# A change to a kernel

A Trainium2 kernel in raw Bass for eight cores. Each change is traced through the code before it is run; then its result is given, and at the end why.

## The inputs

From the reference program:

~~~python
kernel_name = 'mk_seq_postln_d1_jaxref_1024_9dcb24'
def setup_inputs(seed: int = 0):
    np.random.seed(seed)
    _w = jnp.asarray
    def _L0_attn_setup():
        import jax, jax.numpy as jnp
        import numpy as np
        B, S, D = (4, 2048, 1024)
        key = jax.random.key(seed)
        k1, k2 = jax.random.split(key)
        x = jax.random.normal(k1, (B, S, D), dtype=jnp.float32)
        W = jax.random.normal(k2, (2 * D, D), dtype=jnp.float32) * 0.02
        return {'x': x, 'W': W}
    _L0_attn_in = _L0_attn_setup()
    def _L0_ffn_setup():
        import jax, jax.numpy as jnp
        import numpy as np
        DIM = 1024
        def _reference_tuple_inner(x, W_r, W_k, W_v, mu_r, mu_k):
            B, T, C = x.shape
            x_prev = jnp.concatenate([jnp.zeros((B, 1, C), x.dtype), x[:, :-1, :]], axis=1)
            xr = mu_r * x + (1.0 - mu_r) * x_prev
            xk = mu_k * x + (1.0 - mu_k) * x_prev
            r = jax.nn.sigmoid(jnp.einsum('btc,dc->btd', xr, W_r))
            k = jnp.einsum('btc,dc->btd', xk, W_k)
            k_act = jnp.square(jax.nn.relu(k))
            out = r * jnp.einsum('btc,dc->btd', k_act, W_v)
            new_state = x[:, -1, :]
            return (out, new_state)
        key = jax.random.key(seed)
        ks = jax.random.split(key, 6)
        B, T, C = (8, 2048, DIM)
        x = jax.random.normal(ks[0], (B, T, C), dtype=jnp.float32)
        s = 1.0 / np.sqrt(C)
        W_r = jax.random.uniform(ks[1], (C, C), jnp.float32, -s, s)
        W_k = jax.random.uniform(ks[2], (C, C), jnp.float32, -s, s)
        W_v = jax.random.uniform(ks[3], (C, C), jnp.float32, -s, s)
        mu_r = jax.random.uniform(ks[4], (C,), jnp.float32)
        mu_k = jax.random.uniform(ks[5], (C,), jnp.float32)
        return {'x': x, 'W_r': W_r, 'W_k': W_k, 'W_v': W_v, 'mu_r': mu_r, 'mu_k': mu_k}
    _L0_ffn_in = _L0_ffn_setup()
    _d = {
        "L0_attn_x": _L0_attn_in["x"],
        "L0_attn_W": _L0_attn_in["W"],
        "L0_ffn_W_r": _L0_ffn_in["W_r"],
        "L0_ffn_W_k": _L0_ffn_in["W_k"],
        "L0_ffn_W_v": _L0_ffn_in["W_v"],
        "L0_ffn_mu_r": _L0_ffn_in["mu_r"],
        "L0_ffn_mu_k": _L0_ffn_in["mu_k"],
    }
    _x0 = _d["L0_attn_x"]
    _d["L0_attn_x"] = jax.random.normal(jax.random.fold_in(jax.random.key(seed), 1), (8, 2048, 1024), dtype=_x0.dtype)
    del _x0
    return _d
~~~

## The kernel

This version passes the check below. Parts that the changes do not touch are left out, as marked.

~~~python
import contextlib
import itertools
import numpy as np
import concourse.bass as bass
import concourse.mybir as mybir
from concourse.bass_utils import run_bass_kernel_spmd
F32 = mybir.dt.float32
BF16 = mybir.dt.bfloat16
AF = mybir.ActivationFunctionType
ALU = mybir.AluOpType
AX = mybir.AxisListType
S, D = 2048, 1024
NCH = D // 128
# ... lines 14 to 16 left out
KB = 1024
NST = 5
NROW = 6
STG_B = 513 * 4 + 12
ORDER = [15, 14, 13, 12, 11, 10, 9, 8, 7, 3, 6, 2, 5, 1, 4, 0]
POS = {q: p for p, q in enumerate(ORDER)}
def build_program():
    nc = bass.Bass("TRN2", target_bir_lowering=False)
    def din(name, shape):
        return nc.dram_tensor(name, shape, F32, kind="ExternalInput").ap()
# ... lines 27 to 34 left out
    x1t_d = nc.dram_tensor("x1t", [D, S + 128], F32, kind="Internal").ap()
    wc_d = nc.dram_tensor("wc", [3, 2, 7, 512, 512], BF16, kind="Internal").ap()
    ka_d = nc.dram_tensor("ka", [D, S], F32, kind="Internal").ap()
    r_d = nc.dram_tensor("r", [S, D], F32, kind="Internal").ap()
    def at(name, shape, dt, off):
        return nc.alloc_sbuf_tensor_at(name, shape, dt, offset=BASE + off, align_bytes=4).ap()
    def hilo(name, n, w, off):
        hi = at(name + "H", [128, n * w], BF16, off).rearrange("p (c w) -> p c w", w=w)
        lo = at(name + "L", [128, n * w], BF16, off + 2 * n * w).rearrange("p (c w) -> p c w", w=w)
        return hi, lo
    oA, oB, oC, oD, oE, oF, oG = 0, 32 * KB, 64 * KB, 96 * KB, 128 * KB, 160 * KB, 176 * KB
    oST = 192 * KB
    oX = oST + NST * STG_B
    oM = oX + 4 * KB
# ... lines 49 to 55 left out
    STG = [at(f"STG{i}", [128, 513], F32, oST + i * STG_B) for i in range(NST)]
    PROB = at("PROB", [128, 2048], F32, oD)
    PT = [at(f"PT{i}", [128, 1024], BF16, oD + 8 * KB + i * 2 * KB) for i in range(2)]
    Z = [at(f"Z{i}", [128, 1024], F32, oD + 12 * KB + i * 4 * KB) for i in range(2)]
# ... lines 60 to 65 left out
    def unit_out(u):
        return UO[oC + u % 2 * 14 * KB if u < 5 else oG if u < 7 else oF if u == 7 else oE]
# ... lines 68 to 70 left out
    WA = slots("WA", [oE, oE + 8 * KB, oG + 8 * KB, oF + 8 * KB, oF, oC, oG])
    WB = slots("WB", [oA, oA + 8 * KB, oB + 16 * KB, oA + 24 * KB, oA + 16 * KB, oB, oB + 8 * KB])
    W = [WA, WB, WA]
    AC = [[(seven(f"AC{b}{p}H", 256, o), seven(f"AC{b}{p}L", 256, o + 3584)) for p, o in enumerate(offs)]
          for b, offs in enumerate([[oC + 8 * KB, oC + 15 * KB, oC + 22 * KB, oD + 24 * KB],
                                    [oE + 16 * KB, oE + 23 * KB, oD + 10 * KB, oD + 17 * KB]])]
# ... lines 77 to 83 stand in the diff
    MASK = at("MASK", [128, 128], F32, oM + 512)
    MUR = at("MUR", [128, NCH], F32, oM + 1024)
    MUK = at("MUK", [128, NCH], F32, oM + 1056)
    NEGM = at("NEGM", [128, 1], F32, oM + 1088)
    MX4 = at("MX4", [128, 4], F32, oM + 1104)
# ... lines 89 to 91 left out
    BN = at("BN", [128, 12], F32, oM + 1152)
# ... lines 93 to 95 left out
    NEGH = at("NEGH", [128, 1], F32, oM + 1232)
    CONST0 = nc.alloc_sbuf_tensor_at("CONST0", [128, 1], F32, offset=BASE + oM + 1236, align_bytes=4)
    nc.const_aps.register(F32, 0.0, CONST0.ap())
    NM = [at(f"NM{i}", [128, 1], F32, oM + 1240 + 4 * i) for i in range(2)]
# ... lines 100 to 105 stand in the diff
    def sem(name):
        return stack.enter_context(nc.semaphore(name))
    ld_c = sem("ld_c")
    ld_st = [sem(f"ld_st{i}") for i in range(NST)]
    ld_z, st_x1, st_xt = ([sem(f"{n}{i}") for i in range(2)] for n in ("ld_z", "st_x1", "st_xt"))
# ... lines 111 to 117 stand in the diff
    v_step, v_st, v_p, v_pt = sem("v_step"), sem("v_st"), sem("v_p"), sem("v_pt")
    v_negm, v_z, v_var, v_x1 = sem("v_negm"), sem("v_z"), sem("v_var"), sem("v_x1")
    v_ut, v_w, v_mx, v_ac = sem("v_ut"), sem("v_w"), sem("v_mx"), sem("v_ac")
    v_c = {k: sem(f"v_c{k}") for k in (11, 22, 21, 12)}
# ... lines 122 to 131 stand in the diff
    def ws(d, h, cc, w):
        c = slice(h * 512, (h + 1) * 512)
        return "st", d[cc * 128:(cc + 1) * 128, c], w[0][:, cc, c], w[1][:, cc, c]
    CH = []
    N = {}
    def add(name, items):
        N[name] = (len(CH), len(CH) + len(items))
# ... lines 139 to 160 left out
    add("xq1b", [xs(1, cc, XQ[1]) for cc in range(4, 8)])
    unit(10)
    unit(11)
# ... lines 164 to 169 stand in the diff
    def half(name, a, b):
        return N[name][0] + a, N[name][0] + b
    CASTS = {15: half("xq2", 0, 4), 14: half("xq2", 4, 8), 12: N["xq1a"], 11: N["xq1b"],
# ... lines 173 to 175 left out
    MIXES = {ORDER[8 + x]: x for x in range(4)}
# ... lines 177 to 204 left out
    def tokens(n):
        return (3 - n % 8 // 2) * 512
    PROD = {1: (2, 0), 2: (0, 1), 3: (6, 2), 4: (1, 6), 5: (3, 3), 6: (4, 4), 7: (5, 5)}
# ... lines 208 to 215 stand in the diff
        elif k in (6, 7, 5):
            wait(v_u[{6: 2, 7: 3, 5: 4}[k]], n + 1)
        else:
            wait(v_c[{2: 11, 4: 21, 3: 12}[k]], n + 1)
    def summed(g):
        return 8 * (g // 4) + (3, 4, 7, 8)[g % 4]
    def tp(x):
        return TP[0] if x < 4 else TP[1 + x % 2]
    def su(x):
        return SU[0] if x < 4 else SU[x % 2]
    def pair_free(wait, x):
        if x >= 6:
            wait(v_ac, 2 * (x - 1))
        elif x >= 4:
            wait(pe_pv, first(4) + 2)
        elif x > 0:
            wait(v_ac, 2 * x)
    def sync_program(sy):
        def store_unit(u):
            sy.wait_ge(v_w, u + 1)
            o, p = unit_out(u), u % 4
            for h in range(2):
# ... lines 238 to 257 stand in the diff
                    load(n)
                return
            pair_free(sy.wait_ge, x)
            b, p = x // 4 - 8, x % 4
            t0 = (3 - b) * 512
            for e, c in enumerate((p + 4, p)):
                sy.dma_start(out=tp(x)[:, e * 512:(e + 1) * 512],
                             in_=ka_d[c * 128:(c + 1) * 128, t0:t0 + 512]).then_inc(ld_t[x % 2], 16)
        def store_out(o):
            b, (i, j, u) = o // 8, QUARTERS[o % 8]
            t0 = tokens(2 * b) + i * 256
            if b < 4:
# ... lines 270 to 280 stand in the diff
        def load_rows(g):
            if g >= NROW:
# ... lines 283 to 290 stand in the diff
        def store_rows(g):
            t = row0(g)
            if g < 15:
                sy.wait_ge(a_y, g + 1)
                sy.dma_start(out=y_d[t:t + 128, :], in_=X1[g % NROW]).then_inc(st_y[g % NROW], 16)
                return
            for h in range(2):
                c = slice(h * 512, (h + 1) * 512)
                sy.wait_ge(v_y, h + 1)
                sy.dma_start(out=y_d[t:t + 128, c], in_=X1[g % NROW][:, c]).then_inc(st_y[g % NROW], 16)
        for n in range(12):
            load(n)
        sy.dma_start(out=IDN, in_=ident_d).then_inc(ld_c, 16)
        sy.dma_start(out=MASK, in_=mask_d).then_inc(ld_c, 16)
        sy.dma_start(out=MUR, in_=mur_d).then_inc(ld_c, 16)
        sy.dma_start(out=MUK, in_=muk_d).then_inc(ld_c, 16)
# ... lines 307 to 317 left out
        sy.wait_ge(pe_pv, first(8) + 3)
        load_slot(0, 5, ld_w[0])
        load_unit(2)
        load_unit(3)
        for i in range(2):
            sy.wait_ge(st_xt[i], 16 * (POS[7] + 1))
        load_unit(4)
# ... lines 325 to 380 stand in the diff
            sy.wait_ge(st_y[i], 16 * ((16 - i + NROW - 1) // NROW + (1 if i == 15 % NROW else 0)))
    def gpsimd_program(gp):
        done = [0]
        def step(ins):
            ins.then_inc(g_step, 1)
            done[0] += 1
            gp.wait_ge(g_step, done[0])
        def load_z(q):
            gp.dma_start(out=Z[POS[q] % 2], in_=xtok_d[q * 128:(q + 1) * 128, :]).then_inc(ld_z[POS[q] % 2], 16)
        def rstd(m):
            if 16 <= m < 31:
                gp.wait_ge(a_sq, m - 15)
                if m >= 18:
                    gp.wait_ge(a_y, m - 17)
                step(gp.tensor_scalar(VE[m % 2], SQ[m % 2], 1.0 / D, EPS, op0=ALU.mult, op1=ALU.add))
            else:
                gp.wait_ge(v_var, m + 1 if m < 16 else 17)
            gp.tensor_tensor(RS[m % 2], VE[m % 2], NEGH, op=ALU.pow).then_inc(g_rs, 1)
# ... lines 399 to 411 stand in the diff
            else:
                gp.wait_ge(ld_t[x % 2], 32 * ((x - 32) // 2 + 1))
            if x < 5:
                if x > 0:
                    gp.wait_ge(v_ac, 2 * x)
                else:
                    gp.wait_ge(v_w, 12)
            elif x == 5:
                gp.wait_ge(pe_t, t_p(0, 0) + 1)
            else:
                gp.wait_ge(v_ac, 2 * (x - 1))
            a12, a22, a11, a21 = (tp(x)[:, k * 256:(k + 1) * 256] for k in range(4))
            s1, s2, s3, s4 = (su(x)[:, k * 256:(k + 1) * 256] for k in range(4))
            step(gp.tensor_tensor(s1, a21, a22, op=ALU.add))
            gp.tensor_tensor(s3, a11, a21, op=ALU.subtract)
            step(gp.tensor_tensor(s2, s1, a11, op=ALU.subtract))
            gp.tensor_tensor(s4, a12, s2, op=ALU.subtract).then_inc(g_s, 1)
        adds = [0]
        def residual(b, k):
            i, j, u = QUARTERS[k]
            g = 4 * (b - 8) + 2 * u + 1 - i
            c = slice(j * 512, (j + 1) * 512)
            gp.wait_ge(ld_x1[g % NROW], 16 * (g // NROW + 1))
            adds[0] += 1
            gp.wait_ge(v_rm, adds[0])
            gp.tensor_tensor(X1[g % NROW][:, c], X1[g % NROW][:, c], RR[g % NROW][:, c], op=ALU.add).then_inc(g_add, 1)
# ... lines 438 to 440 left out
        for i in range(2):
            dst = x1t_d[i * 512:(i + 1) * 512, 0:128].rearrange("(c p) s -> p c s", p=128)
            gp.dma_start(out=dst, in_=ZERO.rearrange("p (c s) -> p c s", s=128)).then_inc(st_zero, 16)
        gp.wait_ge(v_init, 1)
        gp.wait_ge(pe_p, 64)
        load_z(15)
        load_z(14)
        for m, q in enumerate(ORDER):
            x = MIXES[after(q)] if after(q) in MIXES else None
# ... lines 450 to 461 stand in the diff
                gp.wait_ge(a_xt, 2 * m + i + 1)
                dst = x1t_d[i * 512:(i + 1) * 512, (q + 1) * 128:(q + 2) * 128].rearrange("(c p) s -> p c s", p=128)
                gp.dma_start(out=dst, in_=XTS[i].rearrange("p (c s) -> p c s", s=128)).then_inc(st_xt[i], 16)
            if m < 14:
                gp.wait_ge(st_x1[m % 2], 16 * (m // 2 + 1))
# ... lines 467 to 510 stand in the diff
        def triple(out, a, b, at_first, at_last):
            te.matmul(out, a[0], b[0], start=at_first, stop=False)
            te.matmul(out, a[0], b[1], start=False, stop=False)
            return te.matmul(out, a[1], b[0], start=False, stop=at_last)
        def staged(n):
            te.wait_ge(v_st, plain(n))
        for cc in range(NCH):
# ... lines 518 to 596 left out
        def product(n, k):
            s, u, b = stage(n), n % 2, n // 2
            m, w = PROD[k]
            turn = 7 * n + ORDER_P.index(k)
            ps = bank(n, k)
            if k == 1 and n in (0, 8, 16):
                te.wait_ge(ld_w[s], 32 * (5 if s == 0 else 7))
            elif k == 6 and u == 0:
                te.wait_ge(v_ac, 8 * b + 8)
            elif k == 4 and n == 0:
                te.wait_ge(ld_wg, 32 * 2)
            if turn < 4:
# ... lines 609 to 616 stand in the diff
                    if k in (1, 2) and u == 0 and t == 0:
                        te.wait_ge(v_ac, 8 * b + 2 * p + 1)
                    if s == 0:
# ... lines 620 to 676 left out
    def vector_program(ve):
        done = [0]
        def step(ins):
            ins.then_inc(v_step, 1)
            done[0] += 1
            ve.wait_ge(v_step, done[0])
        def minus(out, high, full):
            return ve.scalar_tensor_tensor(out, high, -1.0, full, op0=ALU.mult, op1=ALU.add)
        def low_st(a, b):
# ... lines 686 to 692 stand in the diff
                ve.wait_ge(a_p, 4 * ss + j + 1)
                ps = PS[(ss % 2) * 4 + j]
                if kind == "K":
                    minus(K[tt][1][:, 4 * h + j, :], K[tt][0][:, 4 * h + j, :], ps).then_inc(v_p, 1)
                else:
                    c = slice(h * 512, (h + 1) * 512)
                    minus(V[tt][1][:, j, c], V[tt][0][:, j, c], ps).then_inc(v_p, 1)
        def flat(t, a, b):
# ... lines 701 to 712 stand in the diff
                ve.wait_ge(st_zero, 32)
            step(ve.tensor_tensor(UT[:, 0:512], b12, b11, op=ALU.subtract))
            ve.tensor_tensor(UT[:, 512:1024], b22, UT[:, 0:512], op=ALU.subtract).then_inc(v_ut, 1)
            for m, f in enumerate((b11, b21, b22)):
                ve.wait_ge(a_w, 5 * u + m + 1)
                minus(ol[:, m, :], oh[:, m, :], f)
            ve.wait_ge(v_ut, 2 * u + 1)
            ve.wait_ge(a_w, 5 * u + 4)
            step(minus(flat(ol, 3, 5), flat(oh, 3, 5), UT))
        def weight_2(u):
            b11, b12, b21, b22, oh, ol = unit_parts(u)
# ... lines 724 to 779 left out
        def variance(m, src, eps):
            for h in range(2):
                st = ve.bn_stats(BN[:, 6 * h:6 * h + 6], src[:, h * 512:(h + 1) * 512])
# ... lines 783 to 785 left out
        def normal(m, buf):
            ve.wait_ge(g_rs, m + 1)
            return ve.tensor_scalar(buf, buf, MV[m % 2][:, 0:1], RS[m % 2],
                                    op0=ALU.subtract, op1=ALU.mult)
        def attn_rows(q):
            m = POS[q]
            ve.wait_ge(ld_z[m % 2], 16 * (m // 2 + 1))
            ve.wait_ge(pe_pv, first(q) + G(q))
            z = Z[m % 2]
            ve.scalar_tensor_tensor(z[:, 0:512], PS[6], RZ[m % 2], z[:, 0:512],
                                    op0=ALU.mult, op1=ALU.add)
            ve.scalar_tensor_tensor(z[:, 512:1024], PS[7], RZ[m % 2], z[:, 512:1024],
                                    op0=ALU.mult, op1=ALU.add).then_inc(v_z, 1)
        def attn_stats(q):
# ... lines 800 to 811 stand in the diff
            ve.wait_ge(a_ac, 2 * x + 1)
            minus(flat(lo, 0, 3), flat(hi, 0, 3), tp(x)[:, 0:768]).then_inc(v_ac, 1)
# ... lines 814 to 819 stand in the diff
        for q in ORDER:
            prev, nxt = before(q), after(q)
            if prev is not None:
                attn_rows(prev)
# ... lines 824 to 850 left out
        def add_up(out, a, ps, count):
            ve.tensor_tensor(out, a, ps, op=ALU.add).then_inc(count, 1)
        def u2(n):
            ve.wait_ge(pe_m[6], n + 1)
            ve.wait_ge(a_u1, n + 1)
            if n > 0:
                ve.wait_ge(v_c[12], n)
            add_up(SN[1], SN[0], bank(n, 6), v_u[2])
        def u3(n):
            ve.wait_ge(pe_m[7], n + 1)
            ve.wait_ge(v_u[2], n + 1)
            if n > 0:
                ve.wait_ge(v_c[21], n)
            add_up(SN[2], SN[1], bank(n, 7), v_u[3])
        def u4(n):
            ve.wait_ge(v_u[3], n + 1)
            add_up(SN[1], SN[1], bank(n, 5), v_u[4])
        def quarter(b, k):
            i, j, u = QUARTERS[k]
            n, s, o = 2 * b + u, b // 4, 8 * b + k
# ... lines 871 to 974 stand in the diff
        quarter(11, 7)
        ve.wait_ge(ld_x1[15 % NROW], 16 * (15 // NROW + 1))
        ve.wait_ge(v_rm, 32)
        step(ve.tensor_tensor(x1[:, 512:1024], x1[:, 512:1024], rr[:, 512:1024], op=ALU.add))
        step(ve.bn_stats(BN[:, 6:12], x1[:, 512:1024]))
        step(ve.bn_aggr(MV[1], BN))
        ve.wait_ge(g_rs, 30)
        ve.tensor_scalar_add(VE[1], MV[1][:, 1:2], EPS).then_inc(v_var, 1)
        ve.wait_ge(g_rs, 32)
        for h in range(2):
            part = x1[:, h * 512:(h + 1) * 512]
            ve.tensor_scalar(part, part, MV[1][:, 0:1], RS[1], op0=ALU.subtract, op1=ALU.mult).then_inc(v_y, 1)
# ... lines 987 to 994 stand in the diff
                sc.wait_ge(pe_p, 4 * ss + j + 1)
                ps = PS[(ss % 2) * 4 + j]
                if kind == "K":
                    sc.copy(K[tt][0][:, 4 * h + j, :], ps).then_inc(a_p, 1)
                else:
                    sc.copy(V[tt][0][:, j, h * 512:(h + 1) * 512], ps).then_inc(a_p, 1)
        def flat(t, a, b):
            return t[:, a:b, :].rearrange("p m w -> p (m w)")
        def weight_unit(u):
            n = N[f"u{u}"][0]
            oh = unit_out(u)[0]
            if u == 8:
                sc.wait_ge(pe_s, first(12) + 4)
            elif u > 8 or u == 6:
                sc.wait_ge(st_w, 32 * u)
# ... lines 1010 to 1017 stand in the diff
        sc.wait_ge(v_init, 1)
        sc.copy(SM[0], NEGH)
# ... lines 1020 to 1060 left out
        def high_p_t(q, g):
            k, w = first(q) + g, wid(q, g)
            sc.wait_ge(pe_t, t_p(q, g) + 1)
            if k >= 2:
                sc.wait_ge(pe_pv, k - 1)
            sc.copy(PT[k % 2][:, 0:w], PS[4 + t_p(q, g) % 2][:, 0:w]).then_inc(a_pt, 1)
        def rows_t(q):
            for i in range(2):
                sc.wait_ge(pe_t, t_x(q, i) + 1)
# ... lines 1070 to 1075 stand in the diff
                sc.wait_ge(pe_pv, first(8) + 3)
            elif x == 4:
                sc.wait_ge(pe_s, 40)
            elif x == 6:
                sc.wait_ge(pe_pv, 40)
                for i in range(2):
                    sc.wait_ge(st_x1[i], 16 * 8)
                    sc.wait_ge(st_xt[i], 16 * 16)
            elif b >= 2 and p == 0:
                sc.wait_ge(pe_m[3], 2 * b - 2)
            if x < 32:
                sc.wait_ge(v_mx, 2 * x + 2)
            else:
                sc.wait_ge(ld_t[x % 2], 32 * ((x - 32) // 2 + 1))
            sc.copy(flat(AC[b % 2][p][0], 0, 3), tp(x)[:, 0:768]).then_inc(a_ac, 1)
        def high_sums(x):
            sc.wait_ge(g_s, x + 1)
            sc.copy(flat(AC[x // 4 % 2][x % 4][0], 3, 7), su(x)).then_inc(a_ac, 1)
# ... lines 1094 to 1099 stand in the diff
            prev, nxt = before(q), after(q)
            high_p_t(q, 0)
            if G(q) > 1:
# ... lines 1103 to 1105 left out
            if q == 8:
                sc.wait_ge(pe_s, first(8) + 3)
# ... lines 1108 to 1120 left out
            if prev is not None and q > 0:
                rows_t(prev)
            if q == 12:
                sc.wait_ge(pe_s, first(12) + 4)
# ... lines 1125 to 1131 stand in the diff
                sc.wait_ge(v_u[2], n)
            sc.copy(SN[0], bank(n, 1)).then_inc(a_u1, 1)
        def finish(b, k):
# ... lines 1135 to 1141 stand in the diff
                sc.activation(out=t, in_=t, func=AF.Square).then_inc(a_ka, 1)
            elif b < 8:
                sc.activation(out=t, in_=t, func=AF.Sigmoid).then_inc(a_sig, 1)
        def stats(m):
            g = m - 16
            x1 = X1[g % NROW]
            sc.wait_ge(g_add, summed(g))
            if g >= 2:
                sc.wait_ge(g_nb, g - 1)
            sc.activation(out=x1, in_=x1, func=AF.Identity, accum_out=SM[m % 2]).then_inc(a_sm, 1)
            sc.wait_ge(a_sm, g + 1)
            sc.activation(out=NM[m % 2], in_=SM[m % 2], func=AF.Identity, scale=-1.0 / D).then_inc(a_nm, 1)
            sc.wait_ge(a_nm, g + 1)
            sc.activation(out=RR[g % NROW], in_=x1, func=AF.Square, bias=NM[m % 2],
                          accum_out=SQ[m % 2]).then_inc(a_sq, 1)
        def rows(m):
            x1 = X1[(m - 16) % NROW]
# ... lines 1159 to 1198 stand in the diff
        blk.sync(sync_program)
        blk.gpsimd(gpsimd_program)
        blk.tensor(tensor_program)
# ... lines 1202 to 1223 left out
~~~

## The check

Each version is built for the chip and then run in the instruction-level simulator with its race detector on. The run must end, and the outputs must be finite and agree with the reference within bounds. A version can fail by a data race, a semaphore race, a deadlock, NaN or inf, wrong values, a read of memory that it has not written, or a refusal by the build. The simulator fills memory that was never written with NaN and refuses most reads of bytes that still belong to an earlier tile. The race detector takes semaphore waits and drains, with what follows from them, as order. Queue order serves between TensorE's matmuls and transposes, except in the row-tile case below; on another engine it does not order a compute instruction's write after an earlier compute instruction's read, whatever the distance. It also counts as data races, when nothing orders them, two engines on one PSUM bank and 32-partition quadrant, reads included; two matmuls from different row tiles of one tiling mode into one bank and quadrant; and two Pool instructions in which different Q7 cores both read or both write the same 16 partitions, the cores being counted from each operand's start partition. A wait on an engine's compute instruction covers its earlier compute instructions. Most reads of SBUF or PSUM bytes last written under another tensor's name are refused, padding included.

## Change 1, to the kernel above

~~~diff
--- before.py
+++ after.py
@@ -77,7 +77,7 @@
     TP = [at(f"TP{i}", [128, 1024], F32, o) for i, o in enumerate([oD + 4 * KB, oB + 24 * KB, oB + 28 * KB])]
     SU = [at(f"SU{i}", [128, 1024], F32, o) for i, o in enumerate([oX, oD])]
     SN = [at(f"SN{i}", [128, 512], F32, o) for i, o in enumerate([oE + 30 * KB, oC + 29 * KB, oD + 4 * KB])]
-    OUT = [at(f"OUT{i}", [128, 512], F32, o) for i, o in enumerate([oD + 6 * KB, oD + 8 * KB])]
+    OUT = [at(f"OUT{i}", [128, 512], F32, o) for i, o in enumerate([oD + 6 * KB, oD + 8 * KB, oST + 4 * STG_B])]
     RR = [at(f"RR{i}", [128, 1024], F32, oA + o * KB) for i, o in enumerate([0, 4, 24, 28, 8, 12])]
     X1 = [at(f"X1_{i}", [128, 1024], F32, o * KB) for i, o in enumerate([16, 20, 32, 36, 40, 44])]
     IDN = at("IDN", [128, 128], F32, oM)
@@ -100,6 +100,8 @@
     NB = [at(f"NB{i}", [128, 1], F32, oM + 1248 + 4 * i) for i in range(2)]
     SM = [at(f"SM{i}", [128, 1], F32, oM + 1256 + 4 * i) for i in range(2)]
     SQ = [at(f"SQ{i}", [128, 1], F32, oM + 1264 + 4 * i) for i in range(2)]
+    MUR1 = at("MUR1", [128, NCH], F32, oM + 1272)
+    MUK1 = at("MUK1", [128, NCH], F32, oM + 1304)
     ZERO = at("ZERO", [128, 512], F32, oX)
     PS = [nc.alloc_psum_tensor(f"ps{i}", [128, 512], F32).ap() for i in range(8)]
     stack = contextlib.ExitStack()
@@ -111,7 +113,8 @@
     st_zero, st_w = sem("st_zero"), sem("st_w")
     ld_w = [sem(f"ld_w{i}") for i in range(3)]
     ld_wg = sem("ld_wg")
-    ld_t, st_o = ([sem(f"{n}{i}") for i in range(2)] for n in ("ld_t", "st_o"))
+    ld_t = [sem(f"ld_t{i}") for i in range(2)]
+    st_o = [sem(f"st_o{i}") for i in range(3)]
     ld_r, ld_x1, st_y = ([sem(f"{n}{i}") for i in range(NROW)] for n in ("ld_r", "ld_x1", "st_y"))
     pe_p, pe_s, pe_t, pe_pv = sem("pe_p"), sem("pe_s"), sem("pe_t"), sem("pe_pv")
     pe_m = {m: sem(f"pe_m{m}") for m in range(1, 8)}
@@ -122,10 +125,10 @@
     v_u = {k: sem(f"v_u{k}") for k in (2, 3, 4)}
     v_rm, v_y, v_init = sem("v_rm"), sem("v_y"), sem("v_init")
     a_st, a_p, a_pt, a_exp, a_xt = sem("a_st"), sem("a_p"), sem("a_pt"), sem("a_exp"), sem("a_xt")
-    a_w, a_ac, a_u1, a_y = sem("a_w"), sem("a_ac"), sem("a_u1"), sem("a_y")
+    a_w, a_mx, a_ac, a_u1, a_y = sem("a_w"), sem("a_mx"), sem("a_ac"), sem("a_u1"), sem("a_y")
     a_re, a_ka, a_sig = sem("a_re"), sem("a_ka"), sem("a_sig")
     a_sm, a_nm, a_sq = sem("a_sm"), sem("a_nm"), sem("a_sq")
-    g_rs, g_nb, g_d, g_s, g_add = sem("g_rs"), sem("g_nb"), sem("g_d"), sem("g_s"), sem("g_add")
+    g_rs, g_nb, g_s, g_add = sem("g_rs"), sem("g_nb"), sem("g_s"), sem("g_add")
     g_step, g_zero = sem("g_step"), sem("g_zero")
     def xs(tt, cc, x):
         return "st", x0_d[cc * 128:(cc + 1) * 128, tt * 512:(tt + 1) * 512], x[0][:, cc, :], x[1][:, cc, :]
@@ -164,6 +167,15 @@
     add("xq0", [xs(0, cc, XQ[0]) for cc in range(NCH)])
     for x in range(32):
         mixed(x)
+    PLACE, NTH, OLD, last = [], [], [], {}
+    for n in range(len(CH)):
+        i = n % NST if n < N["m0"][0] else (n - N["m0"][0]) % 4
+        PLACE.append(i)
+        OLD.append(last.get(i))
+        NTH.append(1 if OLD[n] is None else NTH[OLD[n]] + 1)
+        last[i] = n
+    def landed(wait, n):
+        wait(ld_st[PLACE[n]], 16 * NTH[n])
     n_plain = list(itertools.accumulate(1 if c[0] == "st" else 0 for c in CH))
     def plain(n):
         return n_plain[n]
@@ -208,8 +220,13 @@
     ORDER_P = (1, 2, 6, 7, 5, 4, 3)
     QUARTERS = [(i, j, u) for u in range(2) for i, j in ((0, 0), (1, 1), (1, 0), (0, 1))]
     BANKS = (0, 1, 2, 3, 6, 7)
+    BANKS8 = (4, 5, 2, 3, 6, 7, 0, 1)
     def bank(n, k):
-        return PS[BANKS[(7 * n + ORDER_P.index(k)) % 6]]
+        t = 7 * n + ORDER_P.index(k)
+        return PS[BANKS[t % 6] if t < 14 else BANKS8[(t - 14) % 8]]
+    def kept(wait, n):
+        for i in range(3):
+            wait(st_o[i], 16 * ((n - i + 2) // 3))
     def product_read(wait, n, k):
         if k == 1:
             wait(a_u1, n + 1)
@@ -238,20 +255,22 @@
                 dst = wc_d[u // 4, h, :, p * 128:(p + 1) * 128, :].rearrange("m p w -> p m w")
                 sy.dma_start(out=dst, in_=o[h]).then_inc(st_w, 16)
         def load(n):
-            if n >= NST:
-                old = CH[n - NST]
+            if OLD[n] is not None:
+                old = CH[OLD[n]]
                 if old[0] == "st":
-                    sy.wait_ge(v_st, plain(n - NST))
+                    sy.wait_ge(v_st, plain(OLD[n]))
                 elif old[0] == "m":
                     sy.wait_ge(v_mx, old[2] + 1)
-                elif n - NST == N[f"u{old[2]}"][0]:
+                elif OLD[n] == N[f"u{old[2]}"][0]:
                     store_unit(old[2])
-            dst = STG[n % NST] if CH[n][0] == "m" else STG[n % NST][:, 0:512]
-            sy.dma_start(out=dst, in_=CH[n][1]).then_inc(ld_st[n % NST], 16)
+            dst = STG[PLACE[n]] if CH[n][0] == "m" else STG[PLACE[n]][:, 0:512]
+            sy.dma_start(out=dst, in_=CH[n][1]).then_inc(ld_st[PLACE[n]], 16)
+        def load_half(s, m, h, done):
+            src = wc_d[s, h, m, :, :].rearrange("(c p) w -> p c w", p=128)
+            sy.dma_start(out=W[s][m][:, h], in_=src).then_inc(done, 16)
         def load_slot(s, m, done):
-            src = wc_d[s, :, m, :, :].rearrange("h (c p) w -> p h c w", p=128)
             for h in range(2):
-                sy.dma_start(out=W[s][m][:, h], in_=src[:, h]).then_inc(done, 16)
+                load_half(s, m, h, done)
         def load_unit(x):
             if x < 32:
                 for n in range(*N[f"m{x}"]):
@@ -270,11 +289,11 @@
                 sy.wait_ge(a_ka, o + 1)
                 r0 = j * 512 + u * 256
                 dst = ka_d[r0:r0 + 256, t0:t0 + 256].rearrange("(t p) s -> p t s", p=128)
-                sy.dma_start(out=dst, in_=OUT[o % 2].rearrange("p (t s) -> p t s", s=256)).then_inc(st_o[o % 2], 16)
+                sy.dma_start(out=dst, in_=OUT[o % 3].rearrange("p (t s) -> p t s", s=256)).then_inc(st_o[o % 3], 16)
             else:
                 sy.wait_ge(a_sig, o - 32 + 1)
                 dst = r_d[t0 + u * 128:t0 + u * 128 + 128, j * 512:(j + 1) * 512]
-                sy.dma_start(out=dst, in_=OUT[o % 2]).then_inc(st_o[o % 2], 16)
+                sy.dma_start(out=dst, in_=OUT[o % 3]).then_inc(st_o[o % 3], 16)
         def row0(g):
             n, i = 16 + g // 2, 1 - g % 2
             return tokens(n) + i * 256 + n % 2 * 128
@@ -283,8 +302,7 @@
                 sy.wait_ge(st_y[g % NROW], 16 * (g // NROW))
             else:
                 sy.wait_ge(pe_m[(6, 7, 4)[g // 2]], 16)
-            for i in range(2):
-                sy.wait_ge(st_o[i], 16 * (16 + 4 * (g // 4 + 1)))
+            kept(sy.wait_ge, 40 + g // 4 * 8)
             t = row0(g)
             sy.dma_start(out=RR[g % NROW], in_=r_d[t:t + 128, :]).then_inc(ld_r[g % NROW], 16)
             sy.dma_start(out=X1[g % NROW], in_=x1_d[t:t + 128, :]).then_inc(ld_x1[g % NROW], 16)
@@ -325,56 +343,51 @@
         sy.wait_ge(pe_s, first(4) + 2)
         for m in (6, 2):
             load_slot(0, m, ld_wg)
-        load_unit(5)
+        for x in (5, 6, 7):
+            load_unit(x)
         for b in range(12):
             s = b // 4
-            x = 4 * b + 4
-            def ahead(j):
-                if x + j + 2 < 48:
-                    if x + j + 2 == 8:
-                        for i in range(2):
-                            sy.wait_ge(st_xt[i], 16 * 16)
-                    if x + j + 2 == 32:
-                        for i in range(2):
-                            sy.wait_ge(st_o[i], 16 * 16)
-                    load_unit(x + j + 2)
-            if s < 2:
-                ahead(0)
-                store_out(8 * b)
-                ahead(1)
-                store_out(8 * b + 1)
-                store_out(8 * b + 2)
-                ahead(2)
-                store_out(8 * b + 3)
-                ahead(3)
-                for j in range(4, 8):
-                    store_out(8 * b + j)
-                    if b == 7 and j < 7:
-                        load_rows(2 * j - 8)
-                        load_rows(2 * j - 7)
-                if b == 0:
-                    sy.wait_ge(pe_pv, 40)
-                    sy.wait_ge(pe_s, 40)
-                if b == 4:
-                    sy.wait_ge(pe_m[3], 8)
-                for m in ((0, 1, 4), (5, 3), (6, 2), ())[b % 4]:
-                    load_slot(s + 1, m, ld_w[s + 1])
-            else:
-                ahead(0)
-                if b > 8:
-                    store_rows(4 * (b - 8) - 2)
-                    store_rows(4 * (b - 8) - 1)
-                ahead(1)
-                ahead(2)
-                if 8 < b < 11:
-                    load_rows(4 * (b - 8) + 4)
-                    load_rows(4 * (b - 8) + 5)
-                ahead(3)
-                store_rows(4 * (b - 8))
-                store_rows(4 * (b - 8) + 1)
-                if b < 11:
-                    load_rows(4 * (b - 8) + 6)
-                    load_rows(4 * (b - 8) + 7)
+            for u in range(2):
+                y, t = 4 * b + 4 + 2 * u, 2 * (b - 8) + u
+                def refill(y):
+                    x = y + 4 if y + 4 < 32 else y + 2
+                    if 32 <= x < 48 or y + 4 < 32:
+                        if x == 8:
+                            for i in range(2):
+                                sy.wait_ge(st_xt[i], 16 * 16)
+                        if x == 32:
+                            kept(sy.wait_ge, 32)
+                        load_unit(x)
+                def store(k):
+                    store_out(8 * b + k)
+                    if k in (0, 2, 3, 5, 6) and b % 4 < 3:
+                        i = 5 * (b % 4) + (0, 2, 3, 5, 6).index(k)
+                        if i == 0 and b == 0:
+                            sy.wait_ge(pe_pv, 40)
+                            sy.wait_ge(pe_s, 40)
+                        elif i == 0:
+                            sy.wait_ge(pe_m[3], 8)
+                        if i < 14:
+                            load_half(s + 1, (0, 1, 4, 5, 3, 6, 2)[i // 2], i % 2, ld_w[s + 1])
+                    if b == 7 and 4 <= k < 7:
+                        load_rows(2 * k - 8)
+                        load_rows(2 * k - 7)
+                if s < 2:
+                    store(4 * u)
+                    refill(y)
+                    store(4 * u + 1)
+                    store(4 * u + 2)
+                    refill(y + 1)
+                    store(4 * u + 3)
+                else:
+                    refill(y)
+                    if t > 0:
+                        store_rows(2 * t - 2)
+                        store_rows(2 * t - 1)
+                    refill(y + 1)
+                    if t > 0 and 2 * t + 4 < 16:
+                        load_rows(2 * t + 4)
+                        load_rows(2 * t + 5)
         store_rows(14)
         store_rows(15)
         for i in range(NROW):
@@ -399,13 +412,6 @@
             if 16 <= m < 31:
                 gp.wait_ge(g_rs, m + 1)
                 gp.tensor_tensor(NB[m % 2], NM[m % 2], RS[m % 2], op=ALU.mult).then_inc(g_nb, 1)
-        def change(x):
-            pair_free(gp.wait_ge, x)
-            for e, n in enumerate(range(*N[f"m{x}"])):
-                st = STG[n % NST]
-                gp.wait_ge(ld_st[n % NST], 16 * (n // NST + 1))
-                gp.tensor_tensor(tp(x)[:, e * 512:(e + 1) * 512], st[:, 1:513], st[:, 0:512],
-                                 op=ALU.subtract).then_inc(g_d, 1)
         def sums(x):
             if x < 32:
                 gp.wait_ge(v_mx, 2 * x + 2)
@@ -450,12 +456,7 @@
             rstd(m)
             gp.wait_ge(v_x1, m + 1)
             gp.dma_start(out=x1_d[q * 128:(q + 1) * 128, :], in_=Z[m % 2]).then_inc(st_x1[m % 2], 16)
-            if x is not None:
-                change(x)
-            elif q == 4:
-                change(4)
-                change(5)
-            elif q == 0:
+            if q == 0:
                 sums(4)
                 sums(5)
             for i in range(2):
@@ -467,44 +468,22 @@
                 load_z(ORDER[m + 2])
             if x is not None:
                 sums(x)
-        for b in range(12):
-            x = 4 * b + 4
-            def ahead(f, j):
-                if x + j < (32 if f is change else 48):
-                    f(x + j)
-            if b < 8:
-                if b > 0:
-                    ahead(sums, 0)
-                    ahead(change, 1)
-                    ahead(sums, 1)
-                ahead(change, 2)
-                ahead(change, 3)
-                ahead(sums, 2)
-                ahead(sums, 3)
-                ahead(change, 4)
-                if b == 7:
-                    sums(36)
-            else:
-                m = 16 + 4 * (b - 8)
-                residual(b, 0)
-                ahead(sums, 1)
-                if b > 8:
-                    rstd(m - 2)
-                residual(b, 1)
-                if b > 8:
-                    rstd(m - 1)
-                residual(b, 2)
-                ahead(sums, 2)
-                residual(b, 3)
-                ahead(sums, 3)
-                residual(b, 4)
-                rstd(m)
-                residual(b, 5)
-                rstd(m + 1)
-                ahead(sums, 4)
-                residual(b, 6)
-                if b < 11:
-                    residual(b, 7)
+        for x in range(6, 37):
+            sums(x)
+        for t in range(8):
+            b, k, y = 8 + t // 2, 4 * (t % 2), 36 + 2 * t
+            if y + 1 < 48:
+                sums(y + 1)
+            residual(b, k)
+            if t > 0:
+                rstd(2 * t + 14)
+                rstd(2 * t + 15)
+            residual(b, k + 1)
+            if y + 2 < 48:
+                sums(y + 2)
+            residual(b, k + 2)
+            if t < 7:
+                residual(b, k + 3)
         rstd(30)
         rstd(31)
     def tensor_program(te):
@@ -609,8 +588,11 @@
                 te.wait_ge(a_exp, 40)
             elif turn < 6:
                 te.wait_ge(v_z, 16)
+            elif turn in (14, 15):
+                te.wait_ge(a_xt, 32)
             else:
-                product_read(te.wait_ge, (turn - 6) // 7, ORDER_P[(turn - 6) % 7])
+                old = turn - (6 if turn < 14 else 8)
+                product_read(te.wait_ge, old // 7, ORDER_P[old % 7])
             ac = AC[b % 2]
             for t in range(2 if s == 0 else 1):
                 for p in range(4):
@@ -686,7 +668,7 @@
             for n in range(a, b):
                 _, _, hi, lo = CH[n]
                 ve.wait_ge(a_st, plain(n))
-                minus(lo, hi, STG[n % NST][:, 0:512]).then_inc(v_st, 1)
+                minus(lo, hi, STG[PLACE[n]][:, 0:512]).then_inc(v_st, 1)
         def low_p(ss):
             kind, h, tt = proj(ss)
             for j in range(4):
@@ -701,12 +683,12 @@
             return t[:, a:b, :].rearrange("p m w -> p (m w)")
         def unit_parts(u):
             n = N[f"u{u}"][0]
-            return tuple(STG[(n + k) % NST][:, 0:512] for k in range(4)) + unit_out(u)
+            return tuple(STG[PLACE[n + k]][:, 0:512] for k in range(4)) + unit_out(u)
         def weight_1(u):
             n = N[f"u{u}"][0]
             b11, b12, b21, b22, oh, ol = unit_parts(u)
             for k in range(4):
-                ve.wait_ge(ld_st[(n + k) % NST], 16 * ((n + k) // NST + 1))
+                landed(ve.wait_ge, n + k)
             if u > 0:
                 ve.wait_ge(v_w, u)
             else:
@@ -800,12 +782,12 @@
             ve.wait_ge(v_z, POS[q] + 1)
             variance(POS[q], Z[POS[q] % 2], EPS / 4)
         def mix(x):
-            mu = MUK if x < 16 else MUR
+            mu1 = MUK1 if x < 16 else MUR1
             for e, n in enumerate(range(*N[f"m{x}"])):
                 cc = x % 4 + 4 * (1 - e)
                 t = tp(x)[:, e * 512:(e + 1) * 512]
-                ve.wait_ge(g_d, 2 * x + e + 1)
-                ve.scalar_tensor_tensor(t, t, mu[:, cc:cc + 1], STG[n % NST][:, 0:512],
+                ve.wait_ge(a_mx, 2 * x + e + 1)
+                ve.scalar_tensor_tensor(t, STG[PLACE[n]][:, 0:512], mu1[:, cc:cc + 1], t,
                                         op0=ALU.mult, op1=ALU.add).then_inc(v_mx, 1)
         def low_unit(x):
             hi, lo = AC[x // 4 % 2][x % 4]
@@ -814,6 +796,8 @@
             ve.wait_ge(a_ac, 2 * x + 2)
             minus(flat(lo, 3, 7), flat(hi, 3, 7), su(x)).then_inc(v_ac, 1)
         ve.wait_ge(ld_c, 64)
+        for mu, mu1 in ((MUR, MUR1), (MUK, MUK1)):
+            step(ve.tensor_scalar(mu1, mu, -1.0, 1.0, op0=ALU.mult, op1=ALU.add))
         for g in range(4):
             row_max(15, g)
         neg_max(15)
@@ -871,104 +855,48 @@
             c = 11 + 10 * i + j
             if o == 1:
                 ve.wait_ge(pe_pv, first(0))
-            elif 2 <= o < 64:
-                ve.wait_ge(st_o[o % 2], 16 * (o // 2))
-            elif o >= 66:
-                ve.wait_ge(v_rm, o - 65)
-            elif o >= 64:
-                ve.wait_ge(st_o[o % 2], 16 * 32)
+            elif 3 <= o < 67:
+                ve.wait_ge(st_o[o % 3], 16 * (o // 3))
+            elif o >= 67:
+                ve.wait_ge(v_rm, o - 66)
             ve.wait_ge(pe_m[{11: 2, 22: 5, 21: 4, 12: 3}[c]], n + 1)
             if c == 11:
                 ve.wait_ge(a_u1, n + 1)
             else:
                 ve.wait_ge(v_u[{22: 3, 21: 3, 12: 4}[c]], n + 1)
-            add_up(OUT[o % 2], SN[{11: 0, 22: 2, 21: 2, 12: 1}[c]], bank(n, {11: 2, 22: 5, 21: 4, 12: 3}[c]), v_c[c])
+            add_up(OUT[o % 3], SN[{11: 0, 22: 2, 21: 2, 12: 1}[c]], bank(n, {11: 2, 22: 5, 21: 4, 12: 3}[c]), v_c[c])
             if s == 2:
                 g = 4 * (b - 8) + 2 * u + 1 - i
                 rr = RR[g % NROW][:, j * 512:(j + 1) * 512]
                 ve.wait_ge(ld_r[g % NROW], 16 * (g // NROW + 1))
                 ve.wait_ge(v_c[c], n + 1)
-                ve.tensor_tensor(rr, rr, OUT[o % 2], op=ALU.mult).then_inc(v_rm, 1)
-        quarter(0, 0)
-        attn_rows(0)
+                ve.tensor_tensor(rr, rr, OUT[o % 3], op=ALU.mult).then_inc(v_rm, 1)
         mix(4)
-        attn_stats(0)
-        mix(5)
-        u2(0)
-        normal(15, Z[1]).then_inc(v_x1, 1)
-        u3(0)
-        quarter(0, 1)
-        u4(0)
-        low_unit(4)
-        quarter(0, 2)
-        low_unit(5)
-        mix(6)
-        quarter(0, 3)
-        mix(7)
-        quarter(0, 4)
-        u2(1)
-        low_unit(6)
-        u3(1)
-        quarter(0, 5)
-        u4(1)
-        low_unit(7)
-        quarter(0, 6)
-        quarter(0, 7)
-        for b in range(1, 8):
-            x, n = 4 * b + 4, 2 * b
-            more = x < 32
-            if more:
-                mix(x)
-            quarter(b, 0)
-            low_unit(x)
-            u2(n)
-            if more:
-                mix(x + 1)
-            u3(n)
-            quarter(b, 1)
-            u4(n)
-            low_unit(x + 1)
-            quarter(b, 2)
-            if more:
-                mix(x + 2)
-            quarter(b, 3)
-            if more:
-                mix(x + 3)
-            low_unit(x + 2)
-            quarter(b, 4)
-            u2(n + 1)
-            low_unit(x + 3)
-            u3(n + 1)
-            quarter(b, 5)
-            u4(n + 1)
-            quarter(b, 6)
-            quarter(b, 7)
-        for b in range(8, 12):
-            x, n = 4 * b + 4, 2 * b
-            more = x < 48
-            quarter(b, 0)
-            if more:
-                low_unit(x)
-            u2(n)
-            u3(n)
-            quarter(b, 1)
-            u4(n)
-            if more:
-                low_unit(x + 1)
-            quarter(b, 2)
-            quarter(b, 3)
-            if more:
-                low_unit(x + 2)
-            quarter(b, 4)
-            u2(n + 1)
-            if more:
-                low_unit(x + 3)
-            u3(n + 1)
-            quarter(b, 5)
-            u4(n + 1)
-            quarter(b, 6)
-            if b < 11:
-                quarter(b, 7)
+        for b in range(12):
+            for u in range(2):
+                n, k, y = 2 * b + u, 4 * u, 4 * b + 4 + 2 * u
+                quarter(b, k)
+                if n == 0:
+                    attn_rows(0)
+                    attn_stats(0)
+                    mix(5)
+                if y < 48:
+                    low_unit(y)
+                u2(n)
+                if y + 2 < 32:
+                    mix(y + 2)
+                u3(n)
+                if n == 0:
+                    normal(15, Z[1]).then_inc(v_x1, 1)
+                quarter(b, k + 1)
+                u4(n)
+                if y < 48:
+                    low_unit(y + 1)
+                quarter(b, k + 2)
+                if y + 3 < 32:
+                    mix(y + 3)
+                if n < 23:
+                    quarter(b, k + 3)
         x1, rr = X1[15 % NROW], RR[15 % NROW]
         ve.wait_ge(g_add, 29)
         ve.bn_stats(BN[:, 0:6], x1[:, 0:512])
@@ -987,8 +915,8 @@
     def scalar_program(sc):
         def high_st(a, b):
             for n in range(a, b):
-                sc.wait_ge(ld_st[n % NST], 16 * (n // NST + 1))
-                sc.copy(CH[n][2], STG[n % NST][:, 0:512]).then_inc(a_st, 1)
+                landed(sc.wait_ge, n)
+                sc.copy(CH[n][2], STG[PLACE[n]][:, 0:512]).then_inc(a_st, 1)
         def high_p(ss):
             kind, h, tt = proj(ss)
             for j in range(4):
@@ -1010,8 +938,8 @@
             elif 2 <= u < 5:
                 sc.wait_ge(st_w, 32 * (u - 1))
             for m, k in enumerate((0, 2, 3)):
-                sc.wait_ge(ld_st[(n + k) % NST], 16 * ((n + k) // NST + 1))
-                sc.copy(oh[:, m, :], STG[(n + k) % NST][:, 0:512]).then_inc(a_w, 1)
+                landed(sc.wait_ge, n + k)
+                sc.copy(oh[:, m, :], STG[PLACE[n + k]][:, 0:512]).then_inc(a_w, 1)
             for h in range(2):
                 sc.wait_ge(v_ut, 2 * u + h + 1)
                 sc.copy(flat(oh, 3 + 2 * h, 5 + 2 * h), UT).then_inc(a_w, 1)
@@ -1070,6 +998,14 @@
                 if q < 15:
                     sc.wait_ge(st_xt[i], 16 * POS[q])
                 sc.copy(XTS[i], PS[4 + t_x(q, i) % 2]).then_inc(a_xt, 1)
+        def scale(x):
+            mu = MUK if x < 16 else MUR
+            pair_free(sc.wait_ge, x)
+            for e, n in enumerate(range(*N[f"m{x}"])):
+                cc = x % 4 + 4 * (1 - e)
+                landed(sc.wait_ge, n)
+                sc.activation(out=tp(x)[:, e * 512:(e + 1) * 512], in_=STG[PLACE[n]][:, 1:513],
+                              func=AF.Identity, scale=mu[:, cc:cc + 1]).then_inc(a_mx, 1)
         def high_pieces(x):
             b, p = x // 4, x % 4
             if x == 0:
@@ -1094,6 +1030,7 @@
         def high_unit(x):
             high_pieces(x)
             high_sums(x)
+        sc.wait_ge(ld_c, 64)
         for g in range(4):
             expo(15, g)
         for q in ORDER:
@@ -1125,7 +1062,10 @@
             if q in CASTS and q != 8:
                 high_st(*CASTS[q])
             if q in MIXES:
+                scale(MIXES[q])
                 high_pieces(MIXES[q])
+        scale(4)
+        scale(5)
         def copy_u1(n):
             sc.wait_ge(pe_m[1], n + 1)
             if n > 0:
@@ -1135,7 +1075,7 @@
             i, j, u = QUARTERS[k]
             n, o = 2 * b + u, 8 * b + k
             sc.wait_ge(v_c[11 + 10 * i + j], n + 1)
-            t = OUT[o % 2]
+            t = OUT[o % 3]
             if b < 4:
                 sc.activation(out=t, in_=t, func=AF.Relu).then_inc(a_re, 1)
                 sc.wait_ge(a_re, o + 1)
@@ -1159,40 +1099,36 @@
             sc.wait_ge(g_nb, m - 15)
             sc.activation(out=x1, in_=x1, func=AF.Identity, bias=NB[m % 2], scale=RS[m % 2]).then_inc(a_y, 1)
         for b in range(12):
-            n, x = 2 * b, 4 * b + 4
-            more = x < 48
-            m = 16 + 4 * (b - 8)
-            copy_u1(n)
-            if more and b > 0:
-                high_unit(x)
-            finish(b, 0)
-            if b == 0:
-                rows_t(4)
-                rows_t(0)
-                high_unit(x)
-            if b > 8:
-                stats(m - 2)
-            if more:
-                high_unit(x + 1)
-            if b > 8:
-                stats(m - 1)
-                rows(m - 2)
-                rows(m - 1)
-            for k in range(1, 4):
-                finish(b, k)
-            copy_u1(n + 1)
-            if more:
-                high_unit(x + 2)
-            if b >= 8:
-                stats(m)
-            if more:
-                high_unit(x + 3)
-            if b >= 8:
-                stats(m + 1)
-                rows(m)
-                rows(m + 1)
-            for k in range(4, 8):
-                finish(b, k)
+            for u in range(2):
+                n, k, y, m = 2 * b + u, 4 * u, 4 * b + 4 + 2 * u, 4 * b + 2 * u - 18
+                copy_u1(n)
+                if y < 48:
+                    high_unit(y)
+                if b < 8:
+                    finish(b, k)
+                    if n == 0:
+                        rows_t(4)
+                    if y + 2 < 32:
+                        scale(y + 2)
+                    high_unit(y + 1)
+                    finish(b, k + 1)
+                    if y + 3 < 32:
+                        scale(y + 3)
+                    if n == 0:
+                        rows_t(0)
+                    finish(b, k + 2)
+                    finish(b, k + 3)
+                    continue
+                if n > 16:
+                    stats(m)
+                if y < 48:
+                    high_unit(y + 1)
+                if n > 16:
+                    stats(m + 1)
+                    rows(m)
+                    rows(m + 1)
+                for i in range(4):
+                    finish(b, k + i)
         stats(30)
         rows(30)
     with nc.Block() as blk:
~~~

### Trace

1. Hunks in order.
- `OUT` gains OUT2 at `oST + 4 * STG_B`, the bytes of STG4. `MUR1` and `MUK1` are added at oM+1272 and oM+1304.
- `st_o` goes from 2 to 3 semaphores. `a_mx` is added and `g_d` dropped.
- `PLACE`, `NTH`, `OLD` and `landed` are new: m chunks rotate over 4 staging slots, earlier chunks over 5.
- `BANKS8` uses all eight PSUM banks from turn 14. `kept` counts stores over three semaphores.
- Sync: `load`, `load_half`, `store_out`, `load_rows`, and a new order of refills and stores.
- Pool: `change` is removed, and the sums, residuals and rstd calls are reordered.
- TensorE: turns 14 and 15 wait on `a_xt` 32, later turns on turn-8.
- Vector: slot indices, `mix` with 1-mu, the `mu1` setup, quarters over three OUTs, a new main loop.
- ScalarE: `scale(x)` is new, with a `ld_c` wait, and the tail loop is rewritten with `high_unit(y)` right after `copy_u1(n)`.

2. New constants. `MUR1` occupies oM+1272..1303 and `MUK1` oM+1304..1335. SQ ends at oM+1272, so nothing printed overlaps. From offset 0, 192 KiB + 5*2064 + 4096 + 1336 = 196608 + 10320 + 4096 + 1336 = 212360 bytes. BASE stands in a left-out line, so the total cannot be formed, though growth is only 64 bytes. Vector writes both under their own names after `ve.wait_ge(ld_c, 64)`, each through `step`, which waits for completion. ScalarE reads MUK and MUR behind its own `sc.wait_ge(ld_c, 64)`. Closed.

3. Algebra. The old form was mu*(x - prev) + prev. Now `scale` writes mu*x from `[:, 1:513]` and `mix` adds (1-mu)*prev from `[:, 0:512]`. It is the same function. Scalar pointers are [128,1] on both engines. Legal.

4. OUT2 over STG4. Do m chunks still land there? `(n - N["m0"][0]) % 4` gives 0..3, so no. The last user of slot 4 lies in the eight `xq0` chunks, all of kind "st". Vector reads it in `low_st` after `a_st`, which covers the ScalarE read. The first OUT2 write is quarter(0,2), which follows `step` waits on Vector that cover the old reads. The write comes before any read under the name OUT2.

5. Store counts. For o=3, `wait_ge(st_o[0], 16)` covers store 0; for o=5, `st_o[2]` ≥ 16 covers store 2. `kept(32)` gives (34//3, 33//3, 32//3) = (11, 11, 10), total 32. `kept(40)` gives 14, 13, 13, total 40. The last o is 63: o=66 waits `st_o[0]` 16*22, and 0,3,..,63 are 22 stores. Closed.

6. Staging waits. Chunk m2 goes into the slots of m0, so `OLD` names m0's chunks and the load waits `v_mx` at `old[2] + 1`, the mix that last read the slot. `load_unit(5..7)` before the main loop: m6 waits for mix(4), m7 for mix(5). Vector reaches mix(5) after quarter(0,0), which needs product 2 of n=0 and copy_u1(0). ScalarE's scale(4) and scale(5) precede copy_u1(0) and need only m4 and m5 landed. No ring here.

7. The TP write moved to ScalarE. `pair_free(sc.wait_ge, x)` with x=1..3 waits `v_ac` 2x, the low half of the previous unit, which itself waited for `a_ac` and hence for `g_s`. For x=0 there is no wait. TP0 lies at oD+4 KB, in PROB's upper half, which holds columns from 1024. At q=7 only 8*128 columns are used, and the last upper-half reads, the transposes of q=8, are behind ScalarE's `pe_t` waits. Closed.

8. Banks. Turn 14 takes BANKS8[0]=4 and turn 15 takes 5, held by the transposes read in `rows_t`; `te.wait_ge(a_xt, 32)` asks for sixteen calls of `rows_t`. Turn 16 takes bank 2, whose previous holder is turn 8 (8%6=2). Turn 20 takes bank 0, last held by turn 12. Both match turn-8. Turn 14 is product 1 of n=2. Those calls must therefore finish during the n=0 and n=1 work, which leads to the order around `rows_t`.

9. `a_xt` by hand. In the ScalarE q loop, `if prev is not None and q > 0: rows_t(prev)`. The order ends 5, 1, 4, 0. At q=14 it handles 15, and so on; at q=4 it handles 1; at q=0 nothing. That is fourteen calls with two increments each, so `a_xt` = 28 at the end of the loop. rows_t(4) and rows_t(0) remain for the tail.

10. ScalarE tail, n=0, y=4. New order: `scale(4)`, `scale(5)`, `copy_u1(0)`, `high_unit(4)`, `finish(0, 0)`, `rows_t(4)`. `high_unit(4)` calls `high_sums(4)`, which executes `sc.wait_ge(g_s, x + 1)`, that is `g_s` ≥ 5. The old order ran `rows_t(4)` and `rows_t(0)` before `high_unit(x)` when b == 0.

11. Who makes `g_s` reach 5? Each `sums` increments it once, at `s4`. In the Pool q loop `sums(x)` runs for the four MIXES units, giving 4. The fifth is `sums(4)`, called only under `if q == 0:`, which is m=15; the later loop starts at `range(6, 37)`. Does Pool reach m=15 without rows_t(4)? The iteration m=14 (q=4) executes `gp.wait_ge(a_xt, 2 * m + i + 1)`, which for i=0 is `a_xt` ≥ 29. By step 9 only 28 exist until rows_t(4).

12. The ring closes. ScalarE waits in high_sums(4) for `g_s` 5. Pool waits in m=14 for `a_xt` 29, before it can issue sums(4). `a_xt` 29 comes from rows_t(4), behind high_sums(4) in the same ScalarE program. Could another engine supply either? Printed increments of `a_xt` stand only in `rows_t` and of `g_s` only in `sums`. Waits hold the issuing queue, so neither engine passes its wait. No timing avoids this.

13. The rest, briefly. Sync would stop too: refill(4) loads m8 and first waits `st_xt` at 16*16, which needs the two last row stores. TensorE would stop at turn 14 on `a_xt` 32. The stats, rows and residual order for b ≥ 8 is never reached. Vector's mix placement inside the q loop is left out; an earlier block there would be the same kind of failure.

14. Weighing. Staging slots, OUT2, store counts, bank rotation and the mix formula close on their waits. The one fault found holds on every schedule: ScalarE's high_unit(4) now precedes rows_t(4), while Pool issues sums(4) only after the row transposes of q=4. The forecast is a deadlock at the start of the second phase, with no race, NaN or wrong value expected earlier from the printed lines.

Verdict before the run: it deadlocks (chance of passing: 2 in 100).

### Result

The version deadlocked.

~~~text
DeadlockException: Deadlock detected!
simulate(): machine quiescent with 5 timeline(s) still parked — deadlock:
  Core 0: ACT waits for PL, PL waits for ACT.
  Core 0: ACT is stuck at I-11587 (EventSemaphore, just before kernel.py:1029): g_s (Sem192) is 4 and must be >= 5. PL I-1146 (TensorTensor, kernel.py:434) would add 1, but comes 15 instructions after I-1131, where PL is stuck; 43 more instructions would add to it.
  Core 0: PL is stuck at I-1131 (EventSemaphore, just before kernel.py:465): a_xt (Sem178) is 28 and must be >= 29. ACT I-11595 (TensorCopy, kernel.py:1000) would add 1, but comes 8 instructions after I-11587, where ACT is stuck; 3 more instructions would add to it.
  Core 0: DVE is stuck at I-9794 (EventSemaphore, just before kernel.py:666): a_ac (Sem181) is 9 and must be >= 10. ACT I-11588 (TensorCopy, kernel.py:1029) would add 1, but comes 1 instruction after I-11587, where ACT is stuck; 86 more instructions would add to it.
  Core 0: PE is stuck at I-5775 (EventSemaphore, just before kernel.py:574): v_x1 (Sem159) is 15 and must be >= 16. DVE I-9807 (TensorScalarPtr, kernel.py:770) would add 1, but comes 13 instructions after I-9794, where DVE is stuck.
  Core 0: SP is stuck at I-500 (EventSemaphore, just before kernel.py:292): a_ka (Sem185) is 0 and must be >= 1. ACT I-11592 (Activation, kernel.py:1082) would add 1, but comes 5 instructions after I-11587, where ACT is stuck; 31 more instructions would add to it.
~~~

## Trying a fix

Step 12's ring is the message's ACT wait for `g_s` 5 and PL wait for `a_xt` 29. The DVE line hides another: `low_unit(4)` waits for `a_ac` 10, yet `sums(4)` needs `v_x1` 16 from the later `normal(15, Z[1])`. Both producers must precede those waits.

~~~diff
--- before.py
+++ after.py
@@ -881,4 +881,5 @@
                     attn_stats(0)
                     mix(5)
+                    normal(15, Z[1]).then_inc(v_x1, 1)
                 if y < 48:
                     low_unit(y)
@@ -887,6 +888,4 @@
                     mix(y + 2)
                 u3(n)
-                if n == 0:
-                    normal(15, Z[1]).then_inc(v_x1, 1)
                 quarter(b, k + 1)
                 u4(n)
@@ -1103,10 +1102,10 @@
                 n, k, y, m = 2 * b + u, 4 * u, 4 * b + 4 + 2 * u, 4 * b + 2 * u - 18
                 copy_u1(n)
+                if n == 0:
+                    rows_t(4)
                 if y < 48:
                     high_unit(y)
                 if b < 8:
                     finish(b, k)
-                    if n == 0:
-                        rows_t(4)
                     if y + 2 < 32:
                         scale(y + 2)
~~~

`rows_t(4)` lifts `a_xt` to 30, so Pool reaches `rstd(15)`; `normal(15, Z[1])` then gives `v_x1` 16, and `sums(4)` gives `g_s` 5. No semaphore total or byte of space changes. `rows_t(0)` still precedes `high_unit(6)`. The later refill, bank and row waits close by hand, but they never ran, so a hidden race or a TensorE order in left-out lines is the risk. Chance of passing: 77 in 100.

The patched version passed the check.

The pass confirms that the two moves together let the run end. They cure both rings without a new wait. Given up is `high_unit(4)` right after `copy_u1(0)`, and `low_unit(4)` now follows `normal(15, Z[1])`. No run tested either move alone or the version on a chip. "Both producers must precede those waits" is too strong: by the printed waits, Pool could instead issue `sums(4)` and `sums(5)` before the `a_xt` waits of m=14.

## Why change 1 failed

The rule, from the code and the message, is that an engine's program cannot pass its own unmet wait. Before the change `rows_t(4)` and `rows_t(0)` ran ahead of `high_unit(x)` when b was 0, and `normal(15, Z[1])` ran ahead of `low_unit(4)`. The change reversed `rows_t(4)` and `high_unit(4)` on ScalarE, and `normal(15, Z[1])` and `low_unit(4)` on Vector, and left Pool needing `a_xt` 29 and then `v_x1` 16 before `sums(4)`.

The second ring follows the same rule through three programs: Vector waits for ScalarE's high sums, ScalarE for Pool's `sums(4)`, and Pool, at m=15, for Vector's later `normal`. Mending the ScalarE order alone would have left it.

A chip would hang too: the Trainium skill's page "Debugging Trainium Hangs" lists unsatisfiable semaphore waits as a cause (not run).

The trace in hindsight. The forecast was right, by a true cause. Steps 9 to 12 decided it.

The trace missed that Vector's `low_unit(4)` had also moved ahead of `normal(15, Z[1])`; the patched version moves both engines' blocks.

Step 13 is false twice. "refill(4) loads m8 and first waits `st_xt`" is not where Sync stops: `store(4 * u)` precedes `refill(y)`, and the message has Sync waiting for `a_ka`. "TensorE would stop at turn 14 on `a_xt` 32" is also wrong: it stops on `v_x1`, at a wait in left-out lines. Step 6 is false where it says that `scale(4)` and `scale(5)` "need only m4 and m5 landed": each first calls `pair_free(sc.wait_ge, x)`, which for x=4 and x=5 waits for `pe_pv` at `first(4) + 2`. The message shows that ScalarE got past both.

Step 13 left the Vector q loop open; the message settles that Vector got through it, to `low_unit(4)`. Step 7 leaned on unprinted transposes for its `pe_t` closure.

To carry over. When a change reorders one engine's blocks so that a consuming wait comes before a producing increment, follow that wait to its producer's program and list every wait ahead of the producing instruction there, counting the increments available at that point. Follow each wait that is still unmet in the same way, since a ring may pass through several programs. Do so for each engine whose blocks the change reorders.
